# A change to a kernel

A Trainium2 kernel in raw Bass. Each change is traced through the code before it is run; then its result is given, and at the end why.

## The inputs

From the reference program:

~~~python
kernel_name = 'mk_hybrid_d2_jaxref_r8_c460b9'
~~~

The reference program's inputs, by name, type and shape:

~~~text
L0_attn_a_x: float32 [1, 2048, 256]
L0_attn_a_Wq: float32 [256, 256]
L0_attn_a_Wk: float32 [256, 256]
L0_attn_a_Wv: float32 [256, 256]
L0_attn_a_Wo: float32 [256, 256]
L0_attn_b_Wq: float32 [256, 256]
L0_attn_b_Wk: float32 [256, 256]
L0_attn_b_Wv: float32 [256, 256]
L0_attn_b_Wo: float32 [256, 256]
L0_ffn_w_gate: float32 [1024, 256]
L0_ffn_w_up: float32 [1024, 256]
L0_ffn_w_down: float32 [256, 1024]
L1_attn_a_W_attn: float32 [256, 768]
L1_attn_a_W_proj: float32 [256, 256]
L1_attn_a_lambda_q1: float32 [256]
L1_attn_a_lambda_k1: float32 [256]
L1_attn_a_lambda_q2: float32 [256]
L1_attn_a_lambda_k2: float32 [256]
L1_attn_b_Wkv: float32 [256, 64]
L1_attn_b_Wkup: float32 [64, 256]
L1_attn_b_Wvup: float32 [64, 256]
L1_attn_b_Wq: float32 [256, 256]
L1_attn_b_Wqr: float32 [256, 64]
L1_attn_b_Wkr: float32 [64, 64]
L1_attn_b_Wo: float32 [256, 256]
L1_ffn_weight: float32 [256, 256]
L1_ffn_scale: float32 [256]
~~~

## The kernel

This version passes the check below. Parts that the changes do not touch are left out, as marked.

~~~python
from contextlib import ExitStack
import numpy as np
import concourse.bass as bass
from concourse import mybir
F32 = mybir.dt.float32
F32R = mybir.dt.float32r
BF16 = mybir.dt.bfloat16
I32 = mybir.dt.int32
ALU = mybir.AluOpType
ACT = mybir.ActivationFunctionType
AX = mybir.AxisListType
P = 128
T, D, HID = 2048, 256, 1024
H, DH = 16, 16
NB = T // P
CH = 512
NC = T // CH
BPC = CH // P
KD = D // P
HG = 4
NG = H // HG
NP = HG // 2
VW = DH + 1
HALF = 64
SROWS = 3 * DH
KROWS = SROWS + 2
ROPE = 64
# ... lines 28 to 32 left out
DIFF_SCALE = (D // H // 2) ** -0.5
MAX_NORM = 0.99
LAG = 2
SETS = 3
PAIRS = 2
SLOTS = 3
# ... lines 39 to 54 stand in the diff
        self.units, self.chunk_first, self.chunk_last = [], [], []
        for g in range(NG):
            for c in range(NC):
                self.chunk_first.append(len(self.units))
                for sb in range(BPC * (c + 1) if causal else NB):
                    self.units.append((g, c, sb, max(0, sb - BPC * c) * P if causal else 0))
                self.chunk_last.append(len(self.units) - 1)
        self.n_unit = len(self.units)
        self.n_group = self.n_unit // NG
        self.jobs = []
        for g in range(NG):
            for tb in range(NB):
                end = (tb + 1) * P if causal else T
                for i, s0 in enumerate(range(0, end, CH)):
                    w = min(CH, end - s0)
                    self.jobs += [(g, p, tb, i, s0, w, causal and s0 + w == end) for p in range(NP)]
        self.tiles = [(tb, i, s0, w) for g, p, tb, i, s0, w, _ in self.jobs if p == 0 and g == 0] if rope else []
# ... lines 72 to 83 stand in the diff
        self.shift_exp = s("shift_exp")
        self.rest_ready = s("rest_ready")
        self.rest_used = s("rest_used")
        self.score_ready = s("score_ready")
        self.exp_done = s("exp_done")
        self.mask_done = s("mask_done")
        self.pv_done = s("pv_done")
# ... lines 91 to 96 stand in the diff
    def plan(self):
        width = lambda u: (CH - self.units[u][3]) / CH
        ones, done_at, turned = [], [], None
        for n, (g, p, tb, i, s0, w, diag) in enumerate(self.jobs):
            if self.rope and g == 0 and p == 0:
                ones.append((1.0 * w / CH + 0.3, ("rope", n // NP)))
            ones.append(((1.24 if self.rope else 1.14) * w / CH + (0.34 if self.rope else 0.1), ("max", n)))
            if turned is not None:
                ones.append((0.8, ("mtr", turned)))
# ... lines 106 to 111 left out
        done_at.append(sum(x[0] for x in ones))
# ... lines 113 to 130 left out
        for pt in points:
            while len(hull) > 1 and (hull[-1][1] - hull[-2][1]) * (pt[0] - hull[-2][0]) <= (pt[1] - hull[-2][1]) * (hull[-1][0] - hull[-2][0]):
                hull.pop()
            hull.append(pt)
        def target(x):
            for (x0, y0), (x1, y1) in zip(hull, hull[1:]):
                if x <= x1:
# ... lines 138 to 143 stand in the diff
                steps.append(ones[at][1])
                at += 1
            if step[0] == "score" and step[1] in self.chunk_first and step[2] == 0:
                cell = self.chunk_first.index(step[1])
                while ("mtr", cell) in [x for _, x in ones[at:at + 200]]:
                    given += ones[at][0]
# ... lines 150 to 162 stand in the diff
                steps.append(("save", cell))
# ... lines 164 to 170 stand in the diff
    with ctx:
        def sb(name, shape, dt=F32):
            return ctx.enter_context(nc.sbuf_tensor(name, shape, dt))
        def sem(name):
# ... lines 175 to 181 left out
        ON = HT[:].rearrange("p c k t -> p (c k t)").rearrange("p (b d) -> p b d", d=D)
        VO = sb("VO", [P, NB * H * VW + 2 * DH - VW])
        VALL = VO[:, 0:NB * H * VW].rearrange("p (b h d) -> p b h d", h=H, d=VW)
        VALUES = VALL[:, :, :, 0:DH]
        v_tile = lambda b, h: VO[:, (b * H + h) * VW:(b * H + h) * VW + 2 * DH]
        q_at = next_offset()
        QR = sb("QR", [P, 2 * NP * T], F32R)
        QF = sb_at("QF", [P, 2 * NP * T], F32, q_at)
        k_at = next_offset()
        KR = sb("KR", [P, 2 * NP * T], F32R)
        KF = sb_at("KF", [P, 2 * NP * T], F32, k_at)
        PF = sb("PF", [P, SETS * HG * CH])
# ... lines 194 to 196 left out
        RQ = sb_at("RQ", [P, 2, T], F32R, wa_at)
        wb_at = next_offset()
        WB = sb("WB", [P, 4096])
        RK = sb_at("RK", [P, 2, T], F32R, wb_at)
        WC = sb("WC", [P, 3072])
        MASK = sb("MASK", [P, CH], BF16)
        JUNK = sb("JUNK", [P, BPC * D], BF16)
        OS = sb("OS", [P, CH])
        IDF = sb("IDF", [P, P])
        ONE = sb("ONE", [P, 1])
        CNT = sb("CNT", [P, NB])
# ... lines 208 to 210 left out
        MX = sb("MX", [P, NC, 2 * NP * BPC])
        MRH = sb("MRH", [2 * NP * BPC, P], F32R)
        MRL = sb("MRL", [2 * NP * BPC, P], F32R)
        EM = sb("EM", [P, 2, BPC, HG])
# ... lines 215 to 224 left out
        bank = lambda b, n=CH, o=0: PS[:, b * CH + o:b * CH + o + n]
        GT = QF[:, 0:4096].rearrange("p (m t) -> p m t", t=CH)
        LNH = QF[:, 4096:6144].rearrange("p (x b d) -> p x b d", x=2, d=D)
        OT = QF[:, 6144:8192].rearrange("p (x k t) -> p x k t", x=2, k=KD)
        TH = PF[:, 0:1024].rearrange("p (x t) -> p x t", x=2)
        TA = PF[:, 1024:2048].rearrange("p (x t) -> p x t", x=2)
        Y2 = PF[:, 2048:3072].rearrange("p (b d) -> p b d", d=D)
        CUM = PF[:, 2048:4096].rearrange("p (x k t) -> p x k t", x=2, k=KD)
        CKV = PF[0:LATENT, 3072:4096].rearrange("p (x t) -> p x t", x=2)
# ... lines 234 to 242 stand in the diff
        SIN = KF[0:ROPE, 4096 + T:4096 + 2 * T]
        RA = WA[0:ROPE, 5120:6144].rearrange("p (x t) -> p x t", x=2)
        WGT = WA[:, 0:2048].rearrange("p (k m) -> p k m", k=KD)
        WUT = WA[:, 2048:4096].rearrange("p (k m) -> p k m", k=KD)
        WDT = WA[:, 4096:6144].rearrange("p (m d) -> p m d", d=D)
        sq = lambda w, o: w[:, o:o + KD * D].rearrange("p (k n) -> p k n", k=KD)
        W0 = {x: sq(WB, 512 * i) for i, x in enumerate(("q", "k", "v", "o"))}
        WL = {x: sq(WB, 2048 + 512 * i) for i, x in enumerate(("q", "k", "v", "o"))}
# ... lines 251 to 260 left out
        AR = [WA[:, 4096 + CH * n:4096 + CH * (n + 1)] for n in range(4)] + [WC[:, 1792:2304]]
# ... lines 262 to 274 left out
        x_ins = [x_in] + [sem(f"x_in{c}") for c in range(1, NC)]
# ... lines 276 to 284 left out
        a_ready, a_free = sem("a_ready"), sem("a_free")
# ... lines 286 to 291 left out
        fs_ready = sem("fs_ready")
# ... lines 293 to 306 left out
        def each(*kinds):
            return [(k, c) for k in kinds for c in range(NC)]
        def wave(*kinds):
            return [(kinds[i], c) for t in range(2 * len(kinds) + NC) for i in range(len(kinds)) for c in [t - 2 * i] if 0 <= c < NC]
        start = wave("in", "p0")
        start.insert(start.index(("p0", 0)) + 1, ("wt", 0))
        start.append(("rest", 0))
        PROGRAM = [("in", start), ("A", None), ("", wave("o0", "ffn", "lin", "ffn") + each("p1")), ("B", None),
                   ("", wave("o1", "hyp", "p2")), ("C", None), ("", wave("o2", "hypout"))]
        HAS_NORM = {"in", "o0", "ffn", "lin", "o1", "hyp", "o2"}
# ... lines 317 to 323 stand in the diff
        d_total, a_total = 0, 0
        for kind, steps in PROGRAM:
            if steps is None:
                D_COUNT[kind], A_COUNT[kind] = d_total, a_total
                continue
            pending = False
            for i, (k, c) in enumerate(steps):
                steps[i] = (k, c, d_total, a_total)
                d_banks, a_banks = BANKS[k]
# ... lines 333 to 352 left out
        passed = {n: sem(f"passed_{n}") for n in ("sp", "pool", "dve")}
# ... lines 354 to 356 left out
        def _(sp):
# ... lines 358 to 370 left out
            sp.dma_start(SEL[:], a["rows"]).then_inc(lam_in, 16)
            parts, rope_parts = Count(), Count()
            parts_at = {}
            def project(kind, c, d0):
# ... lines 375 to 379 left out
                for i, (dst, rows) in enumerate(tiles):
# ... lines 381 to 385 left out
                    else:
                        sp.wait_ge(rope_split, rope_parts.next())
                    sp.dma_start(dst.rearrange("i f t -> f i t"), STG[0:rows, n % 2, :, :]).then_inc(parts_out[n % 2], 16)
                    if (kind, c, i) == ("p0", 1, 0):
                        sp.wait_ge(a_free, wt_done)
# ... lines 391 to 396 left out
            def load_stacks(L, group, parity, t=slice(0, T), pieces=range(3)):
                for n in pieces:
                    for dst, w, i in ((QR, "q", (0, 0, 1)[n]), (KR, "k", (0, 1, 0)[n])):
                        x = scr[L.name, w][i, bass.ds(group * (HG * DH), HG * DH), t].rearrange("(q h d) t -> h d q t", q=NP, h=2)
                        for h in range(2):
                            rows = slice(HALF * h + n * DH, HALF * h + (n + 1) * DH)
                            y = dst[rows, bass.ds(parity * (NP * T), NP * T)].bitcast(F32)
                            sp.dma_start(y.rearrange("d (q t) -> d q t", q=NP)[:, :, t], x[h]).then_inc(L.stack_in, 16)
            def parts_in_dram(L, c):
                for i in range(2):
                    sp.wait_ge(parts_out[i], 16 * ((parts_at[L.name, c] + 1 - i) // 2))
            def load_chunk(L, c, pieces=range(3)):
# ... lines 409 to 416 stand in the diff
                    for x in range(2 * NP):
                        h, q = x // NP, x % NP
                        row = HALF * h + SROWS + i
                        dst = QR[row:row + 1, bass.ds(parity * (NP * T) + (q * T + c * CH), CH)].bitcast(F32)
                        sp.dma_start(dst.rearrange("o (b t) -> o b t", t=P), src[x * BPC:(x + 1) * BPC, :].bitcast(F32))\
                            .then_inc(L.max_rows_in, 16)
            def ar_load(L, n):
# ... lines 424 to 445 stand in the diff
                            settled("sp", sp)
                            ar_load(L, n)
                    if step[0] == "rope":
                        n = step[1]
                        tb, i, s0, w = L.tiles[n]
                        sp.wait_ge(ar_made, n + 1)
                        sp.dma_start(scr_ar[tb, :, s0:s0 + w], AR[n % AR_RING][:, 0:w]).then_inc(ar_out[n % AR_RING], 16)
                    if step[0] == "pv" and step[1] in stacks:
                        g, i = stacks[step[1]]
# ... lines 455 to 460 stand in the diff
            def load_rope(L, c, pieces=range(4)):
                if c > 0 and pieces[0] == 0:
                    sp.wait_ge(L.rope_in, c * ROPE_DMAS)
                t = slice(c * CH, (c + 1) * CH)
                for n in pieces:
                    dst, w, i = ((RQ, "q", 0), (RK, "k", 0), (RQ, "q", 1), (RK, "k", 1))[n]
                    for h in range(2):
                        sp.dma_start(dst[HALF * h:HALF * (h + 1), i, t].bitcast(F32), scr_r[w][i, :, t]).then_inc(L.rope_in, 16)
            def attention(L):
# ... lines 470 to 476 left out
                if L.rope:
                    half = NP * T
                    sp.dma_start(KR[SROWS:KROWS, half:2 * half].bitcast(F32), KR[SROWS:KROWS, 0:half].bitcast(F32)).then_inc(L.ones_in, 16)
                attention_steps(L)
            for kind, steps in PROGRAM:
                if steps is None:
                    attention(att[kind])
                    if kind == "A":
                        sp.wait_ge(L0.pv_done, L0.n_unit)
                        for dst, src in ((W2["q"], km(a["L1b_q"])), (W2["o"], km(a["L1b_o"])), (WN, km(a["hyp_w"])),
                                         (SCALE, a["hyp_scale"].partition_broadcast(P)),
                                         (WKV, km(a["kv"])), (WKUP, a["kup"]), (WVUP, a["vup"])):
                            sp.dma_start(dst, src).then_inc(w2_in, 16)
                        half = ROPE // 2
                        for i in range(2):
                            for h in range(2):
                                o = half * (h if i == 0 else 1 - h)
                                dst = slice(o, o + half)
                                src = slice(half * h, half * (h + 1))
                                sp.dma_start(WQR[i][:, :, dst], km(a["qr"])[:, :, src]).then_inc(w2_in, 16)
                                sp.dma_start(WKR[i][:, dst], a["kr"][:, src]).then_inc(w2_in, 16)
# ... lines 498 to 512 left out
            sp.wait_ge(out_dma, 16 * NC)
        @block.gpsimd
        def _(pool):
            g_ = nc.gpsimd
            order = Count()
            def link(ins):
                ins.then_inc(gp, 1)
                pool.wait_ge(gp, order.next())
            consts = Count()
            def constant(ins):
                ins.then_inc(const_ready, 1)
                pool.wait_ge(const_ready, consts.next())
# ... lines 525 to 539 left out
            def suffixes():
                pool.wait_ge(a_free, rest_a0)
                link(g_.memset(TRI, 1.0))
                link(g_.affine_select(out=TRI, in_=TRI, compare_op=ALU.is_gt, fill=0.0, base=0,
                                      pattern=[[-1, P]], channel_multiplier=1))
                link(g_.memset(ONES, 1.0))
                sums = FS.rearrange("p b (h d) -> p b h d", d=DH)
                g_.tensor_copy(sums[:, NB - 2], VALUES[:, NB - 1]).then_inc(fs_ready, 1)
                for n, b in enumerate(range(NB - 3, -1, -1)):
                    pool.wait_ge(fs_ready, n + 1)
# ... lines 550 to 558 stand in the diff
                        rest = VREST[c][:, :, g * HG * DH:(g + 1) * HG * DH].rearrange("p b (j d) -> p b j d", d=DH)
                        g_.tensor_tensor(TV[:, c % 2], rest, EM[:, c % 2].unsqueeze(3).to_broadcast([P, BPC, HG, DH]), ALU.mult)\
                            .then_inc(L.rest_ready, 1)
                        count = CNT[:, BPC * c:BPC * (c + 1)].unsqueeze(2).to_broadcast([P, BPC, HG])
                        g_.tensor_tensor(TZ[:, c % 2], EM[:, c % 2], count, ALU.mult).then_inc(L.rest_ready, 1)
                    if step[0] == "score" and L.diagonal(step[1]):
                        _, u, q = step
                        off = L.units[u][3]
                        tile = PT[:, u % SETS, 2 * q:2 * q + 2, off:off + P]
                        pool.wait_ge(L.exp_done, NP * u + q + 1)
# ... lines 569 to 571 left out
            for kind, steps in PROGRAM:
# ... lines 573 to 580 left out
                for k, c, d0, a0 in steps:
                    if (k, c) == ("p1", 0):
                        pool.wait_ge(w1_in, 16)
                        half = D // 2
                        for n, w in enumerate(("q", "k")):
                            for i in range(2):
                                dst = W1A[w].rearrange("p k (h i d) -> p k h i d", i=2, d=DH // 2)[:, :, :, i, :]
                                o = (2 * i + n) * half
                                src = WAT[:, :, o:o + half].rearrange("p k (h d) -> p k h d", d=DH // 2)
                                for kk in range(KD):
                                    g_.tensor_copy(dst[:, kk], src[:, kk]).then_inc(perm_done, 1)
        @block.tensor
        def _(pe):
            mm = nc.tensor.matmul
# ... lines 595 to 600 left out
            def a_bank():
                n = na.next() - 1
                if n >= 4:
                    pe.wait_ge(a_free, n - 3)
                return 4 + n % 4
# ... lines 606 to 609 left out
            def rope_product(dst, h, left, l0, m, right, r0, n, r, start=True):
                rows = slice(HALF * h, HALF * (h + 1))
                i, k = ROPE_PARTS[r]
                return mm(dst, left[rows, i, l0:l0 + m], right[rows, k, r0:r0 + n], start=start and r == 0, stop=r == len(ROPE_PARTS) - 1)
            def weight_transposes():
                pe.wait_ge(w_nat_in, 16 * 7)
                for w in ("gate", "up"):
                    for k in range(KD):
                        for m0 in range(0, HID // P, 4):
# ... lines 619 to 621 left out
                            ins.then_inc(a_ready, 1)
                for m in range(0, HID // P, 2):
# ... lines 624 to 626 left out
                    ins.then_inc(a_ready, 1)
                for w in ("q", "k", "v", "o"):
# ... lines 629 to 631 left out
                    ins.then_inc(a_ready, 1)
            def norm_transposes(n):
                pe.wait_ge(norm_ready, n + 1)
                for k in range(KD):
# ... lines 636 to 638 left out
                    ins.then_inc(a_ready, 1)
# ... lines 640 to 645 left out
            def main(k, c, d0, a0):
# ... lines 647 to 653 left out
                if k not in ("o0", "o1", "o2"):
                    pe.wait_ge(a_free, HT_AT[norm_of[c]])
                if k in ("p0", "p1"):
                    L, W, _ = PROJ[k]
# ... lines 658 to 665 left out
                if k == "p2":
                    L, W, _ = PROJ[k]
                    b = a_bank()
                    over_k(bank(b)[0:LATENT], lambda kk: WKV[:, kk, :], ht).then_inc(a_ready, 1)
# ... lines 670 to 673 left out
                    pe.wait_ge(a_free, latent_done)
                    for e in range(KD):
                        b = d_bank()
                        mm(bank(b), WKUP[:, e * P:(e + 1) * P], CKV[:, c % 2, :], start=True, stop=True).then_inc(d_ready, 1)
# ... lines 678 to 680 left out
                    for i in range(2):
                        b = d_bank()
                        mm(bank(b)[0:ROPE], WKR[i], CKV[:, c % 2, :], start=True, stop=True).then_inc(d_ready, 1)
                    token_major(lambda kk, i: CKV[:, c % 2, blk(i)], lambda kk: WVUP, 1, a_bank, a_ready)
                if k in ("o0", "o1", "o2"):
                    for kk in range(KD):
# ... lines 687 to 689 left out
                        ins.then_inc(a_ready, 1)
                    pe.wait_ge(a_free, na.k)
                    token_major(lambda kk, i: OT[:, c % 2, kk, blk(i)], lambda kk: OUTW[k][:, kk, :], KD, d_bank, d_ready)
                if k == "ffn":
# ... lines 694 to 697 left out
                    for h in range(BPC // 2):
                        b = d_bank()
                        for i in range(2):
                            for m in range(HID // P):
                                if h == 0 and i == 0:
                                    pe.wait_ge(d_free, d0 + 2 * m + 2)
                                ins = mm(bank(b, D, i * D), GT[:, m, blk(2 * h + i)], WDT[:, m, :], start=m == 0, stop=m == HID // P - 1)
                        ins.then_inc(d_ready, 1)
                if k == "lin":
                    for e in range(KD):
                        for w in ("v", "k", "q"):
                            b, ready = (a_bank(), a_ready) if w == "v" else (d_bank(), d_ready)
                            over_k(bank(b), lambda kk: WL[w][:, kk, e * P:(e + 1) * P], ht).then_inc(ready, 1)
                    pe.wait_ge(d_free, d0 + 2 * KD)
# ... lines 712 to 761 stand in the diff
                        if g > 0 and tb == 0 and i == 0 and L.jobs[job][1] == 0:
                            pe.wait_ge(L.stack_in, (NC + g) * STACK_DMAS)
                        if g == 0 and tb % BPC == 0 and i == 0 and L.jobs[job][1] == 0:
                            pe.wait_ge(L.stack_in, (tb // BPC + 1 if L.causal else NC) * STACK_DMAS)
# ... lines 766 to 785 stand in the diff
                        if n >= PAIRS:
                            pe.wait_ge(L.exp_done, n - PAIRS + 1)
                        dst = [bank(SLOTS + 2 * (n % PAIRS) + h, CH - off) for h in range(2)]
                        for h in range(2):
                            rows = slice(HALF * h, HALF * h + KROWS)
                            ins = mm(dst[h], KR[rows, t0 + sb_ * P:t0 + (sb_ + 1) * P], QR[rows, t0 + c * CH + off:t0 + (c + 1) * CH],
                                     start=True, stop=not L.rope)
                            if not L.rope:
# ... lines 794 to 800 left out
                    if step[0] == "pv":
                        u = step[1]
                        g, c, sb_, off = L.units[u]
                        first, last = u in L.chunk_first, u in L.chunk_last
                        if first and u > 0:
                            pe.wait_ge(L.out_saved, g * NC + c)
                        if L.diagonal(u):
                            pe.wait_ge(L.mask_done, L.mask_no[u] + NP)
                        else:
                            pe.wait_ge(L.exp_done, NP * (u + 1))
                        for j in range(HG):
# ... lines 812 to 818 stand in the diff
            norms = Count()
            norm_of = {}
            for kind, steps in PROGRAM:
                if steps is None:
# ... lines 823 to 825 left out
                if kind == "" and steps[0][0] == "o1":
# ... lines 827 to 839 left out
        def _(act):
            sc = nc.scalar
            na, nd = Count(), Count()
            c_tanh, c_v, c_n2 = Count(), Count(), Count()
            def take(dst, src_of, scale=1.0, rows=P):
                n = na.next() - 1
                act.wait_ge(a_ready, n + 1)
                src = src_of(4 + n % 4)
                if scale == 1.0:
                    return sc.copy(dst, src)
                return sc.mul(dst, src, scale)
            def weight_copies():
                for w in (WGT, WUT):
                    for k in range(KD):
                        for m in range(2):
                            take(w[:, k, m * CH:(m + 1) * CH], bank).then_inc(a_free, 1)
                for m in range(4):
                    take(WDT[:, 2 * m:2 * m + 2, :], lambda b: bank(b).rearrange("p (m d) -> p m d", d=D)).then_inc(a_free, 1)
                for w in ("q", "k", "v", "o"):
                    take(WL[w], lambda b: bank(b).rearrange("p (k e) -> p k e", k=KD)).then_inc(a_free, 1)
            def main(k, c, d0, a0):
                if k == "wt":
                    weight_copies()
                if k == "lin":
                    for e in range(KD):
# ... lines 865 to 867 left out
                        take(VS[:, n % 2, :], bank).then_inc(a_free, 1)
                if k in ("o0", "o1", "o2"):
                    for kk in range(KD):
                        take(OT[:, c % 2, kk, :], bank, 1.0 - LAMBDA_INIT if k == "o1" else 1.0).then_inc(a_free, 1)
                if k == "p2":
                    take(CKV[:, c % 2, :], lambda b: bank(b)[0:LATENT]).then_inc(a_free, 1)
# ... lines 874 to 882 stand in the diff
                        if (w, scale, c, e) == ("q", None, 0, 0):
                            act.wait_ge(lam_done, 1)
                        factor = 1.0 if w == "k" else QSC[:] if scale is None else float(scale)
                        n = parts.next() - 1
# ... lines 887 to 889 left out
                        sc.activation(STG[:, n % 2, 0, :].bitcast(F32R), bank((d0 + i) % 4), ACT.Copy, scale=factor).then_inc(high_ready, 1)
                    if L.rope:
                        for _ in "qk":
                            n = parts.next() - 1
                            act.wait_ge(parts_out[n % 2], 16 * (n // 2))
                            act.wait_ge(rope_ready, rope_parts.next())
                            sc.copy(STG[0:ROPE, n % 2, 0, :].bitcast(F32R), TH[0:ROPE, n % 2, :]).then_inc(high_ready, 1)
                    if (k, c) == ("p0", 0):
                        act.wait_ge(const_ready, N_CONST)
                    for h in range(2):
                        b0 = BPC * c + 2 * h
                        take(VALUES[:, b0:b0 + 2].rearrange("p b h d -> p (b h) d"),
                             lambda b: bank(b).rearrange("p (x d) -> p x d", d=DH)).then_inc(a_free, 1)
                if k == "ffn":
                    for m in range(HID // P):
# ... lines 905 to 909 left out
                        sc.activation(TH[:, n % 2, :], bank((d0 + 2 * m) % 4), ACT.Tanh, scale=0.5).then_inc(tanh_ready, 1)
                if k in ("hyp", "hypout"):
                    act.wait_ge(n2_ready, c_n2.next())
                    sc.activation(NW[:, 5, :], NW[:, 4, :], ACT.Tanh).then_inc(n2_tanh, 1)
            parts, rope_parts = Count(), Count()
            def norm_copies(c):
                for k in range(KD):
                    take(HT[:, c, k, :], bank).then_inc(a_free, 1)
            gates = []
            for kind, steps in PROGRAM:
                if steps is None:
                    L = att[kind]
                    act.sem_inc(L.out_read, 1)
                    for step in L.steps:
                        if step[0] == "shift":
                            cell = step[1]
                            c = cell % NC
                            act.wait_ge(L.neg_ready, cell + 1)
                            act.wait_ge(L.rest_ready, 2 * cell + 2)
                            shift = EM[:, c % 2].rearrange("p b (q h) -> p h q b", h=2)
                            sc.activation(shift, MX[:, c, :].rearrange("p (h q b) -> p h q b", h=2, q=NP), ACT.Exp, scale=-1.0)\
                                .then_inc(L.shift_exp, 1)
                        if step[0] == "score":
                            _, u, q = step
                            off = L.units[u][3]
                            n = NP * u + q
                            act.wait_ge(L.score_ready, 2 * (n + 1))
                            if q == 0 and u >= SETS:
                                act.wait_ge(L.pv_done, u - SETS + 1)
# ... lines 939 to 944 stand in the diff
                            act.wait_ge(L.out_read, cell + 1)
                            sc.copy(OS[:], bank(7)).then_inc(L.out_saved, 1)
                    continue
                pending = None
                for k, c, d0, a0 in steps:
# ... lines 950 to 954 left out
        def _(dve):
# ... lines 956 to 976 left out
            def norm(c):
# ... lines 978 to 982 left out
                if n >= 2:
                    dve.wait_ge(a_free, HT_AT[n - 2])
# ... lines 985 to 1001 left out
            def main(k, c, d0, a0):
                if k in PROJ:
                    L, W, scale = PROJ[k]
                    for w, e in PARTS_ORDER:
                        b = bank_in()
                        factor = 1.0 if w == "k" else QSC[:] if scale is None else float(scale)
                        low_part(P, c_parts.next() - 1, bank(b), factor).then_inc(d_free, 1)
                    if L.rope:
# ... lines 1010 to 1012 left out
                        for w in "qk":
# ... lines 1014 to 1024 left out
                            dve.wait_ge(rope_split, c_ropes.next())
# ... lines 1026 to 1039 left out
                if k == "lin":
                    for e in range(KD):
                        b = bank_in()
                        n = KD * c + e + 1
                        dve.wait_ge(a_free, a0 + e + 1)
# ... lines 1045 to 1058 left out
                if k in ("hyp", "hypout"):
                    if (k, c) == ("hyp", 0):
                        dve.wait_ge(w2_in, 16 * 15)
                    for h in range(2):
                        b = bank_in()
                        v.tensor_tensor(Y2[:, 2 * h:2 * h + 2, :], bank(b).rearrange("p (b d) -> p b d", d=D),
                                        SCALE.unsqueeze(1).to_broadcast([P, 2, D]), ALU.mult).then_inc(d_free, 1)
# ... lines 1066 to 1071 left out
                    dve.wait_ge(n2_ready, c_n2.next())
# ... lines 1073 to 1082 left out
                    for i in range(BPC):
                        x = X[:, BPC * c + i, :]
                        done.append(v.scalar_tensor_tensor(out=x, in0=Y2[:, i, :], scalar=NW[:, 7, i:i + 1], in1=x,
                                                           op0=ALU.mult, op1=ALU.add))
                    if k == "hypout":
                        done[-1].then_inc(x_done, 1)
                        dve.wait_ge(x_done, c + 1)
# ... lines 1090 to 1105 stand in the diff
                        if a >= AR_RING:
                            dve.wait_ge(ar_out[a % AR_RING], 16 * (a // AR_RING))
                        dst, src = AR[a % AR_RING][:, 0:w], bank(slot, w)
                        if s0 + w == (tb + 1) * P:
                            v.tensor_tensor(dst, src, MASK[:, CH - w:CH], ALU.add).then_inc(ar_made, 1)
                        else:
                            v.tensor_copy(dst, src).then_inc(ar_made, 1)
                        dve.wait_ge(ar_made, a + 1)
                        dve.sem_inc(L.slot_free[slot], 1)
                    if step[0] == "max":
                        g, p, tb, i, s0, w, diag = L.jobs[step[1]]
                        c, x = tb // BPC, p * BPC + tb % BPC
                        a = step[1] // NP
# ... lines 1119 to 1127 stand in the diff
                                if junk[h]:
                                    dve.wait_ge(L.slot_free[junk[h][0]], junk[h][1])
                                junk[h] = (slot, uses)
                                other = AR[a % AR_RING][:, 0:w] if L.rope else MASK[:, CH - w:CH]
                                ins = v.tensor_tensor_reduce(out=JUNK[:, h * CH:h * CH + w], in0=src, in1=other,
                                                             scale=1.0, scalar=LOWEST, op0=ALU.add, op1=ALU.max,
                                                             accum_out=MP[:, i, c, y:y + 1])
                            else:
                                ins = v.reduce_max(MP[:, i, c, y:y + 1], src, AX.X)
                            ins.then_inc(L.slot_free[slot], 1)
# ... lines 1138 to 1144 stand in the diff
                        v.reduce_max(MX[:, c, :], MP[:, :, c].rearrange("p i x -> p x i"), AX.X).then_inc(L.neg_ready, 1)
                    if step[0] == "mtr":
                        count = step[1]
                        if count > 0:
                            dve.wait_ge(L.max_rows_in, count * ROW_DMAS)
                        src = bank(slot, P)[0:2 * NP * BPC]
                        v.tensor_scalar(MRH[:], src, -1.0, None, ALU.mult).then_inc(L.rows_high, 1)
                        dve.wait_ge(L.rows_high, count + 1)
                        v.scalar_tensor_tensor(out=MRL[:], in0=src, scalar=-1.0, in1=MRH[:].bitcast(F32), op0=ALU.mult, op1=ALU.subtract)\
                            .then_inc(L.slot_free[slot], 1)
                    if step[0] == "otr":
                        cell = step[1]
                        group, c = divmod(cell, NC)
                        src = bank(slot).rearrange("p (b j d) -> p b j d", b=BPC, j=HG)
                        b0 = BPC * c
                        f = group * HG * DH
                        dst = ON[:, b0:b0 + BPC, f:f + HG * DH].rearrange("p b (j d) -> p b j d", d=DH)
                        if L.zeros:
                            dve.wait_ge(L.rest_ready, 4 + 2 * (cell + 1))
                            dve.wait_ge(L.rest_used, 2 + cell)
                            v.tensor_tensor(RZ[:], src[:, :, :, DH], TZ[:, c % 2], ALU.add).then_inc(L.out_read, 1)
# ... lines 1166 to 1177 stand in the diff
                                .then_inc(L.slot_free[slot], 1)
            def lambdas():
                dve.wait_ge(lam_in, 16 * 5)
                link(*[v.tensor_tensor_reduce(out=JUNK[:, i * D:(i + 1) * D], in0=LV[:, 2 * i, :], in1=LV[:, 2 * i + 1, :], scale=1.0, scalar=0.0,
# ... lines 1182 to 1189 left out
            def attention(L):
# ... lines 1191 to 1194 left out
                if L.rope:
                    dve.wait_ge(a_free, A_COUNT[L_KEY[L.name]])
# ... lines 1197 to 1219 left out
def _shape_constants():
# ... lines 1221 to 1223 left out
    first = (np.arange(P) % DH < DH // 2).astype(np.float32)
# ... lines 1225 to 1236 left out
~~~

## The check

Each version is built for the chip and then run in the instruction-level simulator with its race detector on. The run must end, and the outputs must be finite and agree with the reference within bounds. A version can fail by a data race, a semaphore race, a deadlock, NaN or inf, wrong values, a read of memory that it has not written, or a refusal by the build. The simulator fills memory that was never written with NaN and refuses most reads of bytes that still belong to an earlier tile. The race detector takes semaphore waits and drains, with what follows from them, as order. Queue order serves between TensorE's matmuls and transposes, except in the row-tile case below; on another engine it does not order a compute instruction's write after an earlier compute instruction's read, whatever the distance. It also counts as data races, when nothing orders them, two engines on one PSUM bank and 32-partition quadrant, reads included; two matmuls from different row tiles of one tiling mode into one bank and quadrant; and two Pool instructions in which different Q7 cores both read or both write the same 16 partitions, the cores being counted from each operand's start partition. A wait on an engine's compute instruction covers its earlier compute instructions. Most reads of SBUF or PSUM bytes last written under another tensor's name are refused, padding included.

## Change 1, to the kernel above

~~~diff
--- before.py
+++ after.py
@@ -39,16 +39,15 @@
 AR_RING = 5
 STACK_STEP = 5
 SLACK = 9.0
+REST_ORDER = (0, 1, 2, 3, 4, 5, 6, 7)
+RESTS_FIRST = 2
+REST_STEP = 2
 class Count:
     def __init__(self, base=0):
         self.base, self.k = base, 0
     def next(self):
         self.k += 1
         return self.base + self.k
-def slot_of(n):
-    return (n - 1) % SLOTS, (n - 1) // SLOTS + 1
-def slots_to(n):
-    return [(i, (n - i + SLOTS - 1) // SLOTS) for i in range(SLOTS) if n > i]
 class Layer:
     def __init__(self, name, causal, zeros, rope, sem):
         self.name, self.causal, self.zeros, self.rope = name, causal, zeros, rope
@@ -72,12 +71,13 @@
         self.masked = [u for u in range(self.n_unit) if self.diagonal(u)]
         self.mask_no = {u: NP * n for n, u in enumerate(self.masked)}
         self.plan()
+        self.place()
         s = lambda x: sem(f"{name}_{x}")
         self.stack_in = s("stack_in")
         self.ones_in = s("ones_in")
         self.max_rows_in = s("max_rows_in")
         self.rope_in = s("rope_in")
-        self.slot_ready = s("slot_ready")
+        self.slot_ready = [s(f"slot_ready{i}") for i in range(SLOTS)]
         self.slot_free = [s(f"slot_free{i}") for i in range(SLOTS)]
         self.neg_ready = s("neg_ready")
         self.rows_high = s("rows_high")
@@ -91,6 +91,13 @@
         self.out_saved = s("out_saved")
         self.out_read = s("out_read")
         self.chain = s("chain")
+    def place(self):
+        n, self.slot_at, self.taken = 0, {}, []
+        for step in self.steps:
+            if step[0] in TAKES:
+                self.slot_at[step] = [((n + i) % SLOTS, (n + i) // SLOTS + 1) for i in range(TAKES[step[0]])]
+                n += TAKES[step[0]]
+            self.taken.append([(i, (n - i + SLOTS - 1) // SLOTS) for i in range(SLOTS) if n > i])
     def diagonal(self, u):
         _, c, sb, off = self.units[u]
         return self.causal and sb >= BPC * c
@@ -138,6 +145,7 @@
                     return y0 + (y1 - y0) * (x - x0) / (x1 - x0)
             return total
         steps, late, run, given, at = [], [], 0.0, 0.0, 0
+        rests = list(REST_ORDER) if self.zeros else []
         for cost, step in twos:
             while at < len(ones) and given < target(run + cost / 2):
                 given += ones[at][0]
@@ -150,13 +158,15 @@
                     steps.append(ones[at][1])
                     at += 1
                 if self.zeros:
-                    if cell == 0:
-                        steps.append(("rest",))
+                    while cell == 0 and len(rests) > len(REST_ORDER) - RESTS_FIRST:
+                        steps.append(("rest", rests.pop(0)))
                     steps.append(("shift", cell))
             if late and late[0][0] <= run:
                 steps.append(late.pop(0)[1])
             steps.append(step)
             run += cost
+            if step[0] == "pv" and step[1] % REST_STEP == REST_STEP - 1 and rests:
+                steps.append(("rest", rests.pop(0)))
             if step[0] == "pv" and step[1] in self.chunk_last:
                 assert not late
                 cell = self.chunk_last.index(step[1])
@@ -164,7 +174,7 @@
                 late.append((run + 3.0, ("otr", cell)))
         steps += [x for _, x in ones[at:]]
         self.steps = steps + [x for _, x in late]
-TAKES = {"max": 2, "mtr": 1, "otr": 1, "rope": 1}
+TAKES = {"max": 2, "mtr": 1, "otr": 1, "rope": 1, "rest": 1}
 def build(nc, a, out):
     nc.disable_value_cache = True
     ctx = ExitStack()
@@ -234,9 +244,10 @@
         VH = PF[:, 4096:5120].rearrange("p (k t) -> p k t", k=KD)
         VS = PF[:, 5120:6144].rearrange("p (x t) -> p x t", x=2)
         STG = PF[:, 4096:6144].rearrange("p (x i t) -> p x i t", x=2, i=2)
-        FS = PF[:, 0:(NB - 1) * D].rearrange("p (b d) -> p b d", d=D)
-        TRI = PF[:, (NB - 1) * D:(NB - 1) * D + P]
-        ONES = PF[:, (NB - 1) * D + P:NB * D]
+        UNDER = QF[:, 2 * NP * T // 2:2 * NP * T]
+        FS = UNDER[:, 0:(NB - 1) * D].rearrange("p (b d) -> p b d", d=D)
+        TRI = UNDER[:, (NB - 1) * D:(NB - 1) * D + P]
+        ONES = UNDER[:, (NB - 1) * D + P:NB * D]
         VREST = [WC[:, BPC * D * c:BPC * D * (c + 1)].rearrange("p (b d) -> p b d", d=D) for c in range(NC - 1)]
         VREST.append(WB[:, 0:BPC * D].rearrange("p (b d) -> p b d", d=D))
         COS = KF[0:ROPE, 4096:4096 + T]
@@ -317,7 +328,7 @@
         OUTW = {"o0": W0["o"], "o1": W1A["o"], "o2": W2["o"], "lin": WL["o"]}
         PROJ = {"p0": (L0, W0, T ** -0.5), "p1": (L1, W1A, None), "p2": (L2, W2, (DH + ROPE) ** -0.5)}
         N_TRANSPOSED = 16
-        BANKS = {"in": (0, 0), "wt": (0, N_TRANSPOSED), "rest": (0, NB // 2), "p0": (4, 2), "p1": (4, 2), "p2": (8, 3), "o0": (2, 2), "o1": (2, 2), "o2": (2, 2),
+        BANKS = {"in": (0, 0), "wt": (0, N_TRANSPOSED), "rest": (0, 0), "p0": (4, 2), "p1": (4, 2), "p2": (8, 3), "o0": (2, 2), "o1": (2, 2), "o2": (2, 2),
                  "ffn": (18, 0), "lin": (6, 2), "hyp": (2, 0), "hypout": (2, 0)}
         D_COUNT, A_COUNT, HT_AT = {}, {}, []
         NORM_OF = {}
@@ -409,8 +420,7 @@
                 if c > 0 and len(pieces) and pieces[0] == 0:
                     sp.wait_ge(L.stack_in, c * STACK_DMAS)
                 load_stacks(L, 0, 0, slice(c * CH, (c + 1) * CH), pieces)
-            def max_rows(L, parity, c, ring):
-                slot, uses = slot_of(ring)
+            def max_rows(L, parity, c, slot, uses):
                 sp.wait_ge(L.slot_free[slot], uses)
                 settled("sp", sp)
                 for i, src in enumerate((MRH, MRL)):
@@ -424,22 +434,22 @@
                 tb, i, s0, w = L.tiles[n % len(L.tiles)]
                 sp.dma_start(AR[n % AR_RING][:, 0:w], scr_ar[tb, :, s0:s0 + w]).then_inc(ar_in[n % AR_RING], 16)
             def attention_steps(L):
-                ring = 0
                 n_tiles = NG * len(L.tiles)
                 stacks = {}
                 for g in range(1, NG):
                     for i in range(3):
-                        stacks[max(0, (g - 1) * L.n_group - 1) + STACK_STEP * i] = (g, i)
-                for step in L.steps:
-                    if step[0] in TAKES:
-                        ring += TAKES[step[0]]
+                        if L.zeros and g == 1:
+                            stacks[REST_STEP * (len(REST_ORDER) - RESTS_FIRST) + i] = (g, i)
+                        else:
+                            stacks[max(0, (g - 1) * L.n_group - 1) + STACK_STEP * i] = (g, i)
+                for at, step in enumerate(L.steps):
                     if step[0] == "mtr":
                         g, c = divmod(step[1], NC)
-                        max_rows(L, g & 1, c, ring)
+                        max_rows(L, g & 1, c, *L.slot_at[step][0])
                     if L.rope and step[0] == "max" and L.jobs[step[1]][1] == NP - 1:
                         n = step[1] // NP + AR_RING
                         if len(L.tiles) <= n < n_tiles:
-                            for slot, uses in slots_to(ring):
+                            for slot, uses in L.taken[at]:
                                 sp.wait_ge(L.slot_free[slot], uses)
                             if n - AR_RING < len(L.tiles):
                                 sp.wait_ge(ar_out[n % AR_RING], 16 * (n // AR_RING))
@@ -455,6 +465,10 @@
                         if i == 0:
                             if g > 1:
                                 sp.wait_ge(L.pv_done, (g - 1) * L.n_group)
+                            elif L.zeros:
+                                for n in REST_ORDER:
+                                    slot, uses = L.slot_at["rest", n][0]
+                                    sp.wait_ge(L.slot_free[slot], uses)
                             sp.wait_ge(L.stack_in, (g - 1 + NC) * STACK_DMAS)
                             settled("sp", sp)
                         load_stacks(L, g, g & 1, pieces=range(i, i + 1))
@@ -550,9 +564,12 @@
                     g_.tensor_tensor(sums[:, b], sums[:, b + 1], VALUES[:, b + 1], ALU.add).then_inc(fs_ready, 1)
             def attention_steps(L):
                 for step in L.steps:
-                    if step[0] == "shift":
+                    if step[0] == "save" and L.zeros:
                         cell = step[1]
                         g, c = divmod(cell, NC)
+                        for half in range(2):
+                            slot, uses = L.slot_at["rest", 2 * c + half][0]
+                            pool.wait_ge(L.slot_free[slot], uses)
                         pool.wait_ge(L.shift_exp, cell + 1)
                         pool.wait_ge(L.rest_used, cell + 1)
                         settled("pool", pool)
@@ -712,50 +729,44 @@
                     token_major(lambda kk, i: VH[:, kk, blk(i)], lambda kk: OUTW[k][:, kk, :], KD, d_bank, d_ready)
                 if k in ("hyp", "hypout"):
                     token_major(lambda kk, i: HT[:, c, kk, blk(i)], lambda kk: WN[:, kk, :], KD, d_bank, d_ready)
-            def rest_products():
-                for n in range(NB // 2):
-                    x = a_bank()
-                    for i in range(2):
-                        b = 2 * n + i
-                        dst = bank(x, D, i * D)
-                        if b < NB - 1:
-                            pe.wait_ge(fs_ready, NB - 1 - b)
-                            mm(dst, ONES, FS[:, b], start=True, stop=False)
-                        ins = mm(dst, TRI, VALUES[:, b], start=b == NB - 1, stop=True)
-                    ins.then_inc(a_ready, 1)
+            def rest_product(x, n):
+                for i in range(2):
+                    b = 2 * n + i
+                    dst = bank(x, D, i * D)
+                    if b < NB - 1:
+                        pe.wait_ge(fs_ready, NB - 1 - b)
+                        mm(dst, ONES, FS[:, b], start=True, stop=False)
+                    ins = mm(dst, TRI, VALUES[:, b], start=b == NB - 1, stop=True)
+                return ins
             def max_pair(L, n, slots):
                 g, p, tb, i, s0, w, diag = L.jobs[n]
                 t0 = (g % 2 * NP + p) * T
                 for h in range(2):
                     rows = slice(HALF * h, HALF * h + SROWS)
-                    if slots[h][1]:
-                        pe.wait_ge(L.slot_free[slots[h][0]], slots[h][1])
-                    mm(bank(slots[h][0], w), QR[rows, t0 + tb * P:t0 + (tb + 1) * P], KR[rows, t0 + s0:t0 + s0 + w],
-                       start=True, stop=True).then_inc(L.slot_ready, 1)
+                    slot, uses = slots[h]
+                    if uses > 1:
+                        pe.wait_ge(L.slot_free[slot], uses - 1)
+                    mm(bank(slot, w), QR[rows, t0 + tb * P:t0 + (tb + 1) * P], KR[rows, t0 + s0:t0 + s0 + w],
+                       start=True, stop=True).then_inc(L.slot_ready[slot], 1)
             def attention(L):
                 pe.wait_ge(d_free, D_COUNT[L_KEY[L.name]])
                 pe.wait_ge(a_free, rest_a0 if L.zeros else A_COUNT[L_KEY[L.name]])
                 pe.wait_ge(const_ready, N_CONST)
-                ring = Count()
                 for step in L.steps:
-                    if step[0] in TAKES:
-                        slots = []
-                        for _ in range(TAKES[step[0]]):
-                            n = ring.next()
-                            slot, uses = slot_of(n)
-                            slots.append((slot, uses - 1))
-                        slot = slots[0][0]
-                        if step[0] != "max" and slots[0][1]:
-                            pe.wait_ge(L.slot_free[slot], slots[0][1])
+                    if step in L.slot_at:
+                        slots = L.slot_at[step]
+                        slot, uses = slots[0]
+                        if step[0] != "max" and uses > 1:
+                            pe.wait_ge(L.slot_free[slot], uses - 1)
                     if step[0] == "rest":
-                        rest_products()
+                        rest_product(slot, step[1]).then_inc(L.slot_ready[slot], 1)
                     if step[0] == "rope":
                         tb, i, s0, w = L.tiles[step[1]]
                         if tb % BPC == 0 and i == 0:
                             pe.wait_ge(L.rope_in, (tb // BPC + 1) * ROPE_DMAS)
                         for part in range(len(ROPE_PARTS)):
                             ins = rope_product(bank(slot, w), step[1] % 2, RQ, tb * P, P, RK, s0, w, part)
-                        ins.then_inc(L.slot_ready, 1)
+                        ins.then_inc(L.slot_ready[slot], 1)
                     if step[0] == "max":
                         job = step[1]
                         g, _, tb, i = L.jobs[job][:4]
@@ -766,20 +777,18 @@
                         max_pair(L, job, slots)
                     if step[0] == "mtr":
                         pe.wait_ge(L.neg_ready, step[1] + 1)
-                        nc.tensor.transpose(bank(slot, P)[0:2 * NP * BPC], MX[:, step[1] % NC, :], IDF[:]).then_inc(L.slot_ready, 1)
+                        nc.tensor.transpose(bank(slot, P)[0:2 * NP * BPC], MX[:, step[1] % NC, :], IDF[:]).then_inc(L.slot_ready[slot], 1)
                     if step[0] == "otr":
                         pe.wait_ge(L.out_saved, step[1] + 1)
                         for i in range(BPC):
                             ins = nc.tensor.transpose(bank(slot, P, i * P), OS[:, i * P:(i + 1) * P], IDF[:])
-                        ins.then_inc(L.slot_ready, 1)
+                        ins.then_inc(L.slot_ready[slot], 1)
                     if step[0] == "score":
                         _, u, q = step
                         g, c, sb_, off = L.units[u]
                         t0 = (g % 2 * NP + q) * T
                         if u in L.chunk_first and q == 0:
                             pe.wait_ge(L.max_rows_in, (g * NC + c + 1) * ROW_DMAS)
-                        if L.zeros and (u, q) == (0, 0):
-                            pe.wait_ge(a_free, A_COUNT["A"])
                         if L.rope and (u, q) == (L.n_group, 0):
                             pe.wait_ge(L.ones_in, 16)
                         n = NP * u + q
@@ -812,7 +821,7 @@
                             ins = mm(PS[32 * j:32 * j + 2 * DH, 7 * CH + off:8 * CH], v_tile(sb_, HG * g + j), PT[:, u % SETS, j, off:CH],
                                      start=first, stop=last, tile_position=(0, 32 * j), skip_group_check=True)
                         ins.then_inc(L.pv_done, 1)
-                for slot, uses in slots_to(ring.k):
+                for slot, uses in L.taken[-1]:
                     pe.wait_ge(L.slot_free[slot], uses)
                 pe.wait_ge(L.out_saved, NG * NC)
             pe.wait_ge(const_ready, 1)
@@ -874,9 +883,6 @@
                 if k == "rest":
                     act.wait_ge(lam_dots, 1)
                     sc.activation(LAM[:, 2:4], LAM[:, 4:6], ACT.Exp).then_inc(lam_exp, 1)
-                    for n in range(NB // 2):
-                        b = 2 * n % BPC
-                        take(VREST[n // 2][:, b:b + 2, :], lambda x: bank(x).rearrange("p (b d) -> p b d", d=D)).then_inc(a_free, 1)
                 if k in ("p0", "p1", "p2"):
                     L, W, scale = PROJ[k]
                     for i, (w, e) in enumerate(PARTS_ORDER):
@@ -939,6 +945,12 @@
                             b = SLOTS + 2 * (n % PAIRS)
                             src = PS[:, b * CH:(b + 2) * CH].rearrange("p (h t) -> p h t", h=2)[:, :, 0:CH - off]
                             sc.activation(PT[:, u % SETS, 2 * q:2 * q + 2, off:CH], src, ACT.Exp).then_inc(L.exp_done, 1)
+                        if step[0] == "rest":
+                            slot, uses = L.slot_at[step][0]
+                            b = 2 * step[1] % BPC
+                            act.wait_ge(L.slot_ready[slot], uses)
+                            sc.copy(VREST[step[1] // 2][:, b:b + 2, :], bank(slot).rearrange("p (b d) -> p b d", d=D))\
+                                .then_inc(L.slot_free[slot], 1)
                         if step[0] == "save":
                             cell = step[1]
                             act.wait_ge(L.pv_done, L.chunk_last[cell] + 1)
@@ -1090,16 +1102,16 @@
                     else:
                         link(*done)
             def attention_steps(L):
-                ring, chain = Count(), Count()
+                chain = Count()
                 junk = [None, None]
+                found = {}
                 def clink(ins):
                     ins.then_inc(L.chain, 1)
                     dve.wait_ge(L.chain, chain.next())
-                for step in L.steps:
+                for at, step in enumerate(L.steps):
                     if step[0] in ("mtr", "otr", "rope"):
-                        n = ring.next()
-                        slot = (n - 1) % SLOTS
-                        dve.wait_ge(L.slot_ready, n)
+                        slot, uses = L.slot_at[step][0]
+                        dve.wait_ge(L.slot_ready[slot], uses)
                     if step[0] == "rope":
                         a = step[1]
                         tb, i, s0, w = L.tiles[a]
@@ -1119,9 +1131,9 @@
                         if L.rope and p == 0 and g > 0:
                             dve.wait_ge(ar_in[a % AR_RING], 16 * ((a - len(L.tiles)) // AR_RING + 1))
                         for h in range(2):
-                            n = ring.next()
-                            dve.wait_ge(L.slot_ready, n)
-                            slot, uses = slot_of(n)
+                            slot, uses = L.slot_at[step][h]
+                            dve.wait_ge(L.slot_ready[slot], uses)
+                            found[slot] = uses
                             src = bank(slot, w)
                             y = x + h * NP * BPC
                             if L.rope or diag:
@@ -1138,7 +1150,7 @@
                     if step[0] == "neg":
                         cell = step[1]
                         c = cell % NC
-                        for slot, uses in slots_to(ring.k):
+                        for slot, uses in found.items():
                             dve.wait_ge(L.slot_free[slot], uses)
                         if L.zeros and cell >= NC:
                             dve.wait_ge(L.shift_exp, cell - NC + 1)
@@ -1166,12 +1178,12 @@
                             dve.wait_ge(L.out_read, cell + 2)
                             clink(v.reciprocal(RZ[:], RZ[:]))
                             v.tensor_tensor(TV[:, c % 2], src[:, :, :, 0:DH], TV[:, c % 2], ALU.add).then_inc(L.slot_free[slot], 1)
-                            dve.wait_ge(L.slot_free[slot], slot_of(n)[1])
+                            dve.wait_ge(L.slot_free[slot], uses)
                             v.tensor_tensor(dst, TV[:, c % 2], RZ[:].unsqueeze(3).to_broadcast([P, BPC, HG, DH]), ALU.mult)\
                                 .then_inc(L.rest_used, 1)
                         else:
-                            for other, uses in slots_to(n - 1):
-                                dve.wait_ge(L.slot_free[other], uses)
+                            for other, count in L.taken[at - 1]:
+                                dve.wait_ge(L.slot_free[other], count)
                             v.reciprocal(RZ[:], src[:, :, :, DH]).then_inc(L.out_read, 1)
                             dve.wait_ge(L.out_read, cell + 2)
                             v.tensor_tensor(dst, src[:, :, :, 0:DH], RZ[:].unsqueeze(3).to_broadcast([P, BPC, HG, DH]), ALU.mult)\
~~~

### Trace

1. The hunks, in order.
 - Constants: adds REST_ORDER, RESTS_FIRST=2 and REST_STEP=2; removes `slot_of` and `slots_to`.
 - Layer: `place()` builds `slot_at` and `taken`; `slot_ready` becomes three semaphores.
 - `plan`: two rests go before cell 0, then one after every odd pv. `TAKES` gains "rest".
 - FS, TRI and ONES move from PF[0:4096] to QF[4096:8192]. BANKS["rest"] becomes (0,0).
 - SP: `max_rows` takes its slot; group-1 stacks of the zeros layer move to pv 12, 13, 14 behind the rest slots.
 - Pool: the TV/TZ products move from "shift" to "save" and wait for the VREST copies.
 - PE: `rest_product` uses slot banks 0-2; the wait for A_COUNT["A"] goes.
 - ACT: the copies into VREST move to rest steps.
 - DVE: slots come from `slot_at`; neg waits on `found`; otr waits on `taken[at-1]`.

2. Numbering. `place` gives request n the slot `n % 3` and use `n // 3 + 1`, as the old 1-based `slot_of` did. Keys ("rest",n), ("max",n), ("mtr",cell), ("otr",cell) and ("rope",n) are each unique. `taken[at]` holds the counts after step at, so `taken[at - 1]` equals the old `slots_to(n - 1)`. `uses > 1` with a wait for `uses - 1` matches the old nonzero test. `TAKES` is a module global defined after the class but read only at build time, so the name resolves.

3. Can one semaphore, now increased by two engines, be met by the wrong increment? `slot_free[i]` is raised by ACT for rests and by DVE otherwise. PE issues use k+1 only after `pe.wait_ge(L.slot_free[slot], uses - 1)`, so raise k+1 comes after raise k. `slot_ready[i]` is raised by PE alone, use by use behind those waits, which fixes the order there.

4. Rest placement for the zeros layer. The suffix construction points to a causal layer, 4+8+12+16 = 40 units a group. Rests 0 and 1 come before cell 0; rests 2 to 7 come after pv 1, 3, 5, 7, 9, 11. Save(0) follows pv 3 and needs rests 0, 1; save(1) follows pv 11 and needs 2, 3; save(2) follows pv 23 and needs 4, 5; save(3) follows pv 39 and needs 6, 7. Rest 3 is appended before save(0) in the same iteration. Every Pool wait points backward in the step list.

5. Deadlock between group-1 max and its stacks? SP waits for all eight rest slots at pv 12, and PE's first group-1 max waits for `stack_in`. That max must follow rest 7 in the list. Group 0 has 40 max tiles: cumulative 4, 12, 24, 40 due at units 0, 4, 12, 24. The spread therefore places roughly 24 to 30 tiles by unit 12, below 40, even with slack. Part of the cost function is left out, so this is an estimate, with a wide margin. SP does not wait for pv itself at group 1, so max jobs placed before pv 14 also cause no cycle. Keys 12, 13, 14 and 39, 44, 49 do not collide.

6. Does moving TV/TZ to "save" stall ACT? Shift(cell) waits `2 * cell + 2` on `rest_ready`, whose starting count is 4 as implied by DVE's `4 + 2 * (cell + 1)`. So it needs Pool's save(cell-2). With LAG 2 and at least four units in a chunk, pv up to F-3 precedes score F, and the last unit of cell-2 is at most F-5. Save(cell-2) needs otr(cell-4), flushed before save(cell-3) by `assert not late`. All dependencies run backward. EM is rewritten only after both Pool reads of it; TV only after `rest_used` reaches cell+1, which covers otr(cell-2). These buffers are ordered.

7. FS in QF[4096:8192]. An earlier occupant is LNH (4096:6144). Pool begins with `pool.wait_ge(a_free, rest_a0)`: every norm transpose was copied by ACT before that, so PE's LNH reads and DVE's writes before them are finished. FS is read under the name QF. The overwriters are parity-1 QR loads and row DMAs. The loads wait for all eight rest slots, raised by ACT after PE's products; group-1 rows depend on max jobs that need those loads. Group 0 writes only columns 0:4096. PE later reads rows 0-49 and 64-113 of QR, each written by DMA under QR's name, so no stale QF bytes are read.

8. Rest products in one bank. Rest 0 writes columns 0:256 with a start and a stop, then 256:512 with a new start. The Trainium skill's PSUM page states that the first flag clears the written-bits of the whole bank but not its data; the first half is already complete, so nothing is lost. Rest 7 with b=15 starts on TRI itself. Rest 0 needs `fs_ready` 15, the full Pool chain, which is issued before attention.

9. Removed counts. ACT lost eight `take` calls, PE lost eight `a_bank` calls, and BANKS lost eight; A_COUNT["A"] equals rest_a0, which PE still waits on at entry. Bank 7 and banks 4-6 are therefore free before the first score, and bank 3 through the `d_free` wait at entry. PT's first writes no longer follow FS in PF; the STG reads by DMA precede the row DMAs through `parts_in_dram`, hence precede exp.

10. DVE neg. `found` holds the last max use per slot, and waiting for it covers all earlier MP writes. The dropped mtr/otr waits: MX reuse after PE's transpose is covered because DVE already waited on that mtr's `slot_ready`. MP reuse after the reduce is covered by the same wait, since PE waited `neg_ready` first. JUNK still has its own wait.

11. Tail of layer A. SP loads W2 and the other weights after `L0.pv_done` = n_unit. Formerly Pool's last VREST read preceded the last masks and so the last pv; now save(15) comes after the last mask. Can the DMA overwrite what Pool reads? Cell 15 reads VREST[3] = WB[0:1024]. Cell 14 reads WC[2048:3072], and its read is covered by cell 15's `mask_done`. The addresses of W2, WN and WKV are left out. RK fills all of WB in layer C, while W2["o"] and WN are used after C, so at least those are not in WB. PE and DVE leave A only after otr(15), which waited for the Pool product. An overlap is not shown, though it remains the open place.

12. Legality. ACT copies PSUM fp32 [P,2,256] into SBUF; Pool touches SBUF only; no new SBUF is taken. Six more semaphores are small, though the total is not printed. WB writes by ACT follow PE's earlier weight reads through `slot_ready`.

13. Weighing. No printed line yields a fault. The riskiest access is the overwrite of FS by the parity-1 stack loads, closed by the loop `for n in REST_ORDER` with its `slot_free` waits. The unproved remainder is the late read of VREST[3] against weight loads at unseen addresses. The forecast is a pass.

Verdict before the run: it passes the check (chance of passing: 76 in 100).

### Result

The version passed the check. It also gave the right result on a Trainium2 chip.

## Why change 1 passed

A near version deadlocked:

~~~text
DeadlockException: Deadlock detected!
simulate(): machine quiescent with 5 timeline(s) still parked — deadlock:
  Core 0: PE waits for SP, SP waits for DVE, DVE waits for PE.
  Core 0: PE is stuck at I-3531 (EventSemaphore, just before kernel.py:747): a_stack_in (Sem100) is 768 and must be >= 960. SP I-219 (DMACopy, kernel.py:415) would add 16, but comes 14 instructions after I-200, where SP is stuck; 35 more instructions would add to it.
[cut]
~~~

From that version to this one:

~~~diff
--- before.py
+++ after.py
@@ -439,6 +439,8 @@
                 for g in range(1, NG):
                     for i in range(3):
-                        first = REST_STEP * len(REST_ORDER) + LAG if L.zeros and g == 1 else max(0, (g - 1) * L.n_group - 1)
-                        stacks[first + STACK_STEP * i] = (g, i)
+                        if L.zeros and g == 1:
+                            stacks[REST_STEP * (len(REST_ORDER) - RESTS_FIRST) + i] = (g, i)
+                        else:
+                            stacks[max(0, (g - 1) * L.n_group - 1) + STACK_STEP * i] = (g, i)
                 for at, step in enumerate(L.steps):
                     if step[0] == "mtr":
@@ -563,5 +565,5 @@
             def attention_steps(L):
                 for step in L.steps:
-                    if step[0] == "shift":
+                    if step[0] == "save" and L.zeros:
                         cell = step[1]
                         g, c = divmod(cell, NC)
~~~

Most fragile is where SP loads group 1's stacks in layer A. `plan` appends `("mtr", turned)` after a `max`, so cell 3's mtr follows the first group-1 `max`, for which PE waits on `L.stack_in` to reach (4 + 1) × 192 = 960. At an mtr SP waits in `max_rows` on `L.slot_free`, raised by DVE after PE's transpose. The loads must therefore precede that mtr in SP's order.

The near version put the pieces at pv 18, 23 and 28. PE stopped with `a_stack_in` at 768, needing 960. One named DMA plus 35 more is 36, all of groups 1 to 3, so no group-1 piece had been issued. SP's I-200 is likely the `max_rows` wait for cell 3: SP waits for DVE, DVE for PE, PE for SP.

This version uses `stacks[REST_STEP * (len(REST_ORDER) - RESTS_FIRST) + i]`, so pv 12, 13 and 14. Rest 7 comes after pv 11, so the `slot_free` waits that guard FS also point backward. The deciding rule is the code's in-order waits together with the message. The Pool move from "shift" to "save" is not in the printed cycle.

The trace in hindsight. Step 5 decided it, asking the right question about group-1 `max` and its stacks. Two parts are false. "wide margin": the near version had met the first group-1 `max`, after all 40 tiles, before issuing its pv 18 load, so it falls fewer than six units past pv 12. "max jobs placed before pv 14 also cause no cycle": cell 3's mtr placed there would stop SP before the last piece. The step overlooked that mtr.

Step 13 ranked the FS overwrite first; the load position was tighter. Step 5's tile estimate rested on left-out cost lines, step 6's LAG spacing on partly left-out `plan` lines. Step 11's doubt about weight loads over VREST[3] is settled for the checked run by the pass; the separate chip result was also right.

To carry over. When an in-order DMA queue's loads are moved to a later step, list every wait that queue meets before them, here `max_rows` at an mtr, and check that none needs work queued behind the consumer of those loads.
